# Moving one of the twelve per-chunk Y-spread copies from ScalarE to VectorE in the narrow-window sampling pipeline, with recounted semaphore waits

A Trainium2 kernel in raw Bass, reviewed for correctness before it was run.

## The reference

~~~python
import numpy as np
import jax
import jax.numpy as jnp
def _softmax(x, axis=-1):
    return jax.nn.softmax(x, axis=axis)
def _gelu(x):
    return jax.nn.gelu(x, approximate=True)
def _silu(x):
    return jax.nn.silu(x)
def _sigmoid(x):
    return jax.nn.sigmoid(x)
def _layernorm(x, axis=-1, eps=1e-05):
    m = jnp.mean(x, axis=axis, keepdims=True)
    v = jnp.var(x, axis=axis, keepdims=True)
    return (x - m) / jnp.sqrt(v + eps)
def _scatter_add(tgt, idx, src, axis=0):
    return tgt.at[idx].add(src)
def _segment_sum(src, seg, n):
    return jax.ops.segment_sum(src, seg, n)
kernel_name = 'mk_conv_preact_d1_conv_nchw64_r2_aed84a'
def setup_inputs(seed: int=0):
    np.random.seed(seed)
    _w = jnp.asarray
    def _rec_inputs():
        import jax
        import jax.numpy as jnp
        _gk = jax.random.key(seed)
        x = 7.22e-05 + 1 * jax.random.normal(jax.random.fold_in(_gk, 1), (8, 32, 64, 64), jnp.float32)
        return x
    x = _rec_inputs()
    def _L0_conv_setup():
        import jax, jax.numpy as jnp
        import numpy as np
        K = 3
        PAD = K // 2
        IN_C = 32
        OUT_C = 32
        B, H, W = (8, 64, 64)
        def _conv2d(x, w, b, pad):
            out = jax.lax.conv_general_dilated(x, w, window_strides=(1, 1), padding=[(pad, pad), (pad, pad)], dimension_numbers=('NCHW', 'OIHW', 'NCHW'))
            return out + b[None, :, None, None]
        def _deconv2d(x, w, b):
            w2 = jnp.flip(w, axis=(-2, -1)).transpose(1, 0, 2, 3)
            return _conv2d(x, w2, b, K - 1 - 1)
        def _bilinear_sample(x, py, px):
            Hh, Ww = (x.shape[-2], x.shape[-1])
            y0 = jnp.floor(py)
            x0 = jnp.floor(px)
            out = jnp.zeros((x.shape[0],) + py.shape, dtype=x.dtype)
            for dy in (0.0, 1.0):
                for dx in (0.0, 1.0):
                    yi = y0 + dy
                    xi = x0 + dx
                    wy = 1.0 - jnp.abs(py - yi)
                    wx = 1.0 - jnp.abs(px - xi)
                    valid = (yi >= 0) & (yi < Hh) & (xi >= 0) & (xi < Ww)
                    yc = jnp.clip(yi, 0, Hh - 1).astype(jnp.int32)
                    xc = jnp.clip(xi, 0, Ww - 1).astype(jnp.int32)
                    v = x[:, yc, xc]
                    out = out + v * (wy * wx * valid.astype(x.dtype))[None]
            return out
        def _deform_conv2d(x, offset, w, b):
            Bn, C, Hh, Ww = x.shape
            off = offset.reshape(Bn, K * K, 2, Hh, Ww)
            ky, kx = jnp.meshgrid(jnp.arange(K), jnp.arange(K), indexing='ij')
            base_y = (jnp.arange(Hh) - PAD)[None, :, None] + ky.reshape(-1, 1, 1)
            base_x = (jnp.arange(Ww) - PAD)[None, None, :] + kx.reshape(-1, 1, 1)
            py = base_y.astype(x.dtype) + off[:, :, 0]
            px = base_x.astype(x.dtype) + off[:, :, 1]
            sampled = jax.vmap(_bilinear_sample)(x, py, px)
            wk = w.reshape(w.shape[0], w.shape[1], -1)
            return jnp.einsum('bckhw,ock->bohw', sampled, wk) + b[None, :, None, None]
        def _block(x, dc_w, dc_b, of_w, of_b, dw, db):
            h = jax.nn.relu(_deconv2d(x, dc_w, dc_b))
            offset = _conv2d(h, of_w, of_b, PAD)
            return jax.nn.relu(_deform_conv2d(h, offset, dw, db))
        key = jax.random.key(seed)
        ks = jax.random.split(key, 8)
        s = 0.05
        return {'x': jax.random.normal(ks[0], (B, IN_C, H, W), jnp.float32), 'deconv_w': jax.random.normal(ks[1], (4, IN_C, 32, K, K), jnp.float32) * s, 'deconv_b': jnp.zeros((4, 32), jnp.float32), 'off_w': jax.random.normal(ks[2], (4, 2 * K * K, 32, K, K), jnp.float32) * s, 'off_b': jnp.zeros((4, 2 * K * K), jnp.float32), 'dcn_w': jax.random.normal(ks[3], (4, IN_C, 32, K, K), jnp.float32) * s, 'dcn_b': jnp.zeros((4, IN_C), jnp.float32), 'fin_off_w': jax.random.normal(ks[4], (2 * K * K, 2 * IN_C, K, K), jnp.float32) * s, 'fin_off_b': jnp.zeros((2 * K * K,), jnp.float32), 'fin_dcn_w': jax.random.normal(ks[5], (OUT_C, 2 * IN_C, K, K), jnp.float32) * s, 'fin_dcn_b': jnp.zeros((OUT_C,), jnp.float32)}
    _L0_conv_all = _L0_conv_setup()
    _L0_conv_in = {k: v for k, v in _L0_conv_all.items() if k in ('deconv_w', 'deconv_b', 'off_w', 'off_b', 'dcn_w', 'dcn_b', 'fin_off_w', 'fin_off_b', 'fin_dcn_w', 'fin_dcn_b')}
    del _L0_conv_all
    return {'x': x, 'L0_conv_deconv_w': _L0_conv_in['deconv_w'], 'L0_conv_deconv_b': _L0_conv_in['deconv_b'], 'L0_conv_off_w': _L0_conv_in['off_w'], 'L0_conv_off_b': _L0_conv_in['off_b'], 'L0_conv_dcn_w': _L0_conv_in['dcn_w'], 'L0_conv_dcn_b': _L0_conv_in['dcn_b'], 'L0_conv_fin_off_w': _L0_conv_in['fin_off_w'], 'L0_conv_fin_off_b': _L0_conv_in['fin_off_b'], 'L0_conv_fin_dcn_w': _L0_conv_in['fin_dcn_w'], 'L0_conv_fin_dcn_b': _L0_conv_in['fin_dcn_b']}
def reference(x, L0_conv_deconv_w, L0_conv_deconv_b, L0_conv_off_w, L0_conv_off_b, L0_conv_dcn_w, L0_conv_dcn_b, L0_conv_fin_off_w, L0_conv_fin_off_b, L0_conv_fin_dcn_w, L0_conv_fin_dcn_b):
    import jax
    import jax.numpy as jnp
    def _L0_conv_ref(x, deconv_w, deconv_b, off_w, off_b, dcn_w, dcn_b, fin_off_w, fin_off_b, fin_dcn_w, fin_dcn_b):
        import jax, jax.numpy as jnp
        import numpy as np
        K = 3
        PAD = K // 2
        IN_C = 32
        OUT_C = 32
        B, H, W = (8, 64, 64)
        def _conv2d(x, w, b, pad):
            out = jax.lax.conv_general_dilated(x, w, window_strides=(1, 1), padding=[(pad, pad), (pad, pad)], dimension_numbers=('NCHW', 'OIHW', 'NCHW'))
            return out + b[None, :, None, None]
        def _deconv2d(x, w, b):
            w2 = jnp.flip(w, axis=(-2, -1)).transpose(1, 0, 2, 3)
            return _conv2d(x, w2, b, K - 1 - 1)
        def _bilinear_sample(x, py, px):
            Hh, Ww = (x.shape[-2], x.shape[-1])
            y0 = jnp.floor(py)
            x0 = jnp.floor(px)
            out = jnp.zeros((x.shape[0],) + py.shape, dtype=x.dtype)
            for dy in (0.0, 1.0):
                for dx in (0.0, 1.0):
                    yi = y0 + dy
                    xi = x0 + dx
                    wy = 1.0 - jnp.abs(py - yi)
                    wx = 1.0 - jnp.abs(px - xi)
                    valid = (yi >= 0) & (yi < Hh) & (xi >= 0) & (xi < Ww)
                    yc = jnp.clip(yi, 0, Hh - 1).astype(jnp.int32)
                    xc = jnp.clip(xi, 0, Ww - 1).astype(jnp.int32)
                    v = x[:, yc, xc]
                    out = out + v * (wy * wx * valid.astype(x.dtype))[None]
            return out
        def _deform_conv2d(x, offset, w, b):
            Bn, C, Hh, Ww = x.shape
            off = offset.reshape(Bn, K * K, 2, Hh, Ww)
            ky, kx = jnp.meshgrid(jnp.arange(K), jnp.arange(K), indexing='ij')
            base_y = (jnp.arange(Hh) - PAD)[None, :, None] + ky.reshape(-1, 1, 1)
            base_x = (jnp.arange(Ww) - PAD)[None, None, :] + kx.reshape(-1, 1, 1)
            py = base_y.astype(x.dtype) + off[:, :, 0]
            px = base_x.astype(x.dtype) + off[:, :, 1]
            sampled = jax.vmap(_bilinear_sample)(x, py, px)
            wk = w.reshape(w.shape[0], w.shape[1], -1)
            return jnp.einsum('bckhw,ock->bohw', sampled, wk) + b[None, :, None, None]
        def _block(x, dc_w, dc_b, of_w, of_b, dw, db):
            h = jax.nn.relu(_deconv2d(x, dc_w, dc_b))
            offset = _conv2d(h, of_w, of_b, PAD)
            return jax.nn.relu(_deform_conv2d(h, offset, dw, db))
        in_module = x
        x = _block(x, deconv_w[0], deconv_b[0], off_w[0], off_b[0], dcn_w[0], dcn_b[0])
        in_prev = jnp.zeros_like(x)
        for i in range(1, 4):
            in_cur = x + in_prev
            x = _block(in_cur, deconv_w[i], deconv_b[i], off_w[i], off_b[i], dcn_w[i], dcn_b[i])
            in_prev = in_cur
        x_cat = jnp.concatenate((x, in_module), axis=1)
        offset = _conv2d(x_cat, fin_off_w, fin_off_b, PAD)
        return _deform_conv2d(x_cat, offset, fin_dcn_w, fin_dcn_b)
    def _gn(v, G=32, eps=1e-05):
        B_, C_, H_, W_ = v.shape
        g = v.reshape(B_, G, C_ // G, H_, W_)
        m = jnp.mean(g, axis=(2, 3, 4), keepdims=True)
        s = jnp.var(g, axis=(2, 3, 4), keepdims=True)
        return ((g - m) / jnp.sqrt(s + eps)).reshape(v.shape)
    def _ln_c(v, eps=1e-06):
        m = jnp.mean(v, axis=1, keepdims=True)
        s = jnp.var(v, axis=1, keepdims=True)
        return (v - m) / jnp.sqrt(s + eps)
    def _ln_t(v, eps=1e-05):
        m = jnp.mean(v, axis=-1, keepdims=True)
        s = jnp.var(v, axis=-1, keepdims=True)
        return (v - m) / jnp.sqrt(s + eps)
    def _to_tokens(v):
        B_, C_, H_, W_ = v.shape
        return v.reshape(B_, C_, H_ * W_).transpose(0, 2, 1)
    def _from_tokens(t, like):
        B_, C_, H_, W_ = like.shape
        return t.transpose(0, 2, 1).reshape(B_, C_, H_, W_)
    x = x + _L0_conv_ref(_gn(x), L0_conv_deconv_w, L0_conv_deconv_b, L0_conv_off_w, L0_conv_off_b, L0_conv_dcn_w, L0_conv_dcn_b, L0_conv_fin_off_w, L0_conv_fin_off_b, L0_conv_fin_dcn_w, L0_conv_fin_dcn_b)
    return x
_drawn_inputs = setup_inputs
def setup_inputs(seed=0):
    import zlib
    import numpy as np
    out = dict(_drawn_inputs(seed))
    spreads = {'L0_conv_deconv_b': (0.0, 0.1),
     'L0_conv_off_b': (0.0, 0.378),
     'L0_conv_dcn_b': (0.0, 0.1),
     'L0_conv_fin_off_b': (0.0, 0.1),
     'L0_conv_fin_dcn_b': (0.0, 0.1)}
    factors = {}
    for name, (base, spread) in spreads.items():
        noise = np.random.default_rng([zlib.crc32(name.encode()), seed]).standard_normal(out[name].shape)
        drawn = base * np.exp(spread * noise) if base else spread * noise
        out[name] = jnp.asarray(drawn.astype(out[name].dtype))
    for name, factor in factors.items():
        out[name] = (out[name] * factor).astype(out[name].dtype)
    return out
~~~

## The kernel before

This version passed the check below.

Parts that the change does not touch are left out, as marked.

~~~python
import itertools
import concourse.bass as bass
import numpy as np
from concourse import mybir
from contextlib import ExitStack
ACT = mybir.ActivationFunctionType
ALU = mybir.AluOpType
AX = mybir.AxisListType
F32 = mybir.dt.float32
F16 = mybir.dt.float16
I32 = mybir.dt.int32
LAYERS = 4
GROUPS = 2
IMG = 4
CH = 32
SIDE = 64
TAPS = 9
PIX = SIDE * SIDE
BLK = 4
COLS = 32
CPX = BLK * COLS
BANDS = SIDE // BLK
CHUNKS = 2 * BANDS
BLOCKS = COLS // BLK
BPX = BLK * BLK
MARGIN = 6
HP = SIDE + 2 * MARGIN
LANES = 4
LANE_COLS = HP // LANES
LANE = HP * LANE_COLS
XSIZE = (SIDE + 2) * HP
UNITS = 2
STRIPES = 4
UNIT_ROWS = 32
STRIPE_ROWS = 16
STRIPE = STRIPE_ROWS * COLS
ITEMS = UNITS * IMG
SHEETS = UNIT_ROWS * LANE_COLS
BANKFULS = (SHEETS + 127) // 128
OFF_SLOTS = 4
SCALE = 2048.0
BOUND0, BOUND1 = 10.0, 9.0
EPS = 1e-5
MAGIC = 12582912.0
BAND_SIZE = IMG * 2 * CH * CPX
AXIS = 16
class Shape:
    def __init__(self, kind, sources):
        self.kind, self.sources = kind, sources
        self.win = 11 if kind == 0 else 16
        self.tiles = 1 if kind == 0 else 2
        self.npos = self.win * self.win // self.tiles
        if kind == 0:
            self.lanes = [(0, 33 * j, 3 if j < 3 else 2) for j in range(LANES)]
        else:
            self.lanes = [(j // 2, 64 * (j % 2), 4) for j in range(LANES)]
        self.batches = 2 if kind == 1 else 1
        self.blocks = BLOCKS // self.batches
        self.px = CPX // self.batches
        self.ngr = 12
        self.size = 3 * self.px
        self.halves = 3 - sources
        self.taps = TAPS if sources == 2 else 5
        self.unit = self.taps * BPX
        units = [(w, pair) for w in range(self.blocks) for pair in range(2)]
        count = {4: 2, 8: 3, 16: 6}[self.blocks * sources]
        step = 2 // sources
        edges = [(len(units) // step * n + count - 1) // count * step for n in range(count + 1)]
        self.parts = [units[a:b] for a, b in zip(edges, edges[1:])]
        self.after = {2: [4, 9], 3: [4, 7, 10], 6: [2, 4, 6, 8, 10, 11]}[count]
        self.sum_after = 1
        ends = sorted({self.sum_after, *self.after, self.ngr - 1})
        self.runs = {g: range(e + 1, g + 1) for e, g in zip([-1, *ends], ends)}
        self.next_at = 0 if kind == 0 else self.after[0]
        self.lag = 3 - self.batches
        self.ps_uses = self.batches * count + 1
        self.smp_size = BLOCKS * 2 * self.unit
def build(nc, t):
    ctx = ExitStack()
    with ctx:
        def sb(name, shape, dt=F32):
            return ctx.enter_context(nc.sbuf_tensor(name, shape, dt))
        def sem(name):
            return ctx.enter_context(nc.semaphore(name))
        off_store = nc.dram_tensor("off_store", (BANDS, IMG, 2, CH, CPX), F32)
        ht_store = [nc.dram_tensor(f"ht_store{n}", (LANES, HP, LANE_COLS, n, 128), F32) for n in (1, 2)]
        Y_SLOTS, X_SLOTS = 3, 4
        X = sb("X", [128, GROUPS * XSIZE + 48])
        H = sb("H", [128, XSIZE + 48])
        A = sb("A", [128, 2, 36 * CPX])
        VT = sb("VT", [128, 2, 32 * 128])
        YC = sb("YC", [128, X_SLOTS, 3 * CPX])
        SMP = sb("SMP", [128, 2, 2 * TAPS * CPX])
        TMP = sb("TMP", [128, 2, CPX])
        HB = sb("HB", [128, 2, TAPS * CPX])
        DIST = sb("DIST", [128, TAPS * CPX])
        HL = sb("HL", [128, 2, 2, TAPS * CPX], F16)
        FOFF = sb("FOFF", [128, OFF_SLOTS, STRIPE])
        PXC = sb("PXC", [128, STRIPE])
        PXB = sb("PXB", [128, STRIPE])
        W = sb("W", [128, 2, TAPS * CH])
        CW = sb("CW", [128, TAPS * 64])
        REL = sb("REL", [128, 2, 128])
        SEL = sb("SEL", [128, 5, 128], F16)
        BIAS = sb("BIAS", [128, 3 * (LAYERS + 1)])
        CONST = sb("CONST", [128, LAYERS + 1 + 1 + 4 + 4])
        FAR = sb("FAR", [128, CPX + CHUNKS + 16])
        ST = sb("ST", [128, 64])
        FLAG = sb("FLAG", [128, 3], I32)
        IDENT = sb("IDENT", [128, 128])
        P = ctx.enter_context(nc.psum_tensor("P", [128, Y_SLOTS + X_SLOTS, 512], F32))
        PS = ctx.enter_context(nc.psum_tensor("PS", [128, 512], F32))
        HAT_BIAS = CONST[:, LAYERS + 1:LAYERS + 2]
        AXIS_MASK = CONST[:, LAYERS + 2:LAYERS + 6]
        LIMITS = CONST[:, LAYERS + 6:LAYERS + 10]
# ... lines 116 to 125 left out
        gn_root = sem("gn_root")
        final_loaded = sem("final_loaded")
        final_ready = sem("final_ready")
        x_back = sem("x_back")
        out_stored = sem("out_stored")
        bias_step = sem("bias_step")
        conv_full = sem("conv_full")
        conv_act = sem("conv_act")
        conv_dve = sem("conv_dve")
        ht_full = sem("ht_full")
        ht_copied = sem("ht_copied")
        ht_stored = sem("ht_stored")
        off_full = sem("off_full")
        off_ready = sem("off_ready")
        off_stored = [sem(f"off_stored{i}") for i in range(OFF_SLOTS)]
        range_done = sem("range_done")
        flag_step = sem("flag_step")
        hb_full = [sem(f"hb_full{i}") for i in range(2)]
        abs_done = sem("abs_done")
        clamp_done = sem("clamp_done")
        hat_step = sem("hat_step")
        hats_full = sem("hats_full")
        y_full = sem("y_full")
        y_ready = sem("y_ready")
        x_full = sem("x_full")
        product_done = sem("product_done")
        vt_full = [sem(f"vt_full{i}") for i in range(2)]
        ps_full = sem("ps_full")
        ps_free = sem("ps_free")
        res_done = sem("res_done")
        turn = sem("turn")
        stepwise = [conv_full, conv_act, conv_dve, ht_full, ht_copied, ht_stored, off_full, off_ready, *off_stored, range_done,
                    flag_step, *hb_full, abs_done, clamp_done, hat_step, hats_full, y_full, y_ready, x_full, product_done,
                    *vt_full, ps_full, ps_free, res_done, turn]
        credit = [(y_ready, Y_SLOTS), (product_done, X_SLOTS), (x_full, 1), (ps_full, 2), (ps_free, 1), (res_done, 2), (turn, 1)]
        def x_view(group, row, col, rows, cols):
            start = group * XSIZE + (row + 1) * HP + col + MARGIN
            return X[:, bass.ds(start, rows * HP)].rearrange("p (r c) -> p r c", c=HP)[:, :, 0:cols]
        def h_view(row, col, rows, cols):
            start = (row + 1) * HP + col + MARGIN
            return H[:, bass.ds(start, rows * HP)].rearrange("p (r c) -> p r c", c=HP)[:, :, 0:cols]
        def staged(sources, unit, n, count):
            width = 512 * sources
            return (A if unit == 0 else VT)[:, :, :].rearrange("p a b -> p (a b)")[0:count, width * n:width * (n + 1)]
        def sheet(unit, n):
            return SHEETS * unit + 128 * n, min(128, SHEETS - 128 * n)
        def out_view(group, row, col, cols):
            start = group * XSIZE + row * SIDE + col
            return X[:, bass.ds(start, BLK * SIDE)].rearrange("p (r c) -> p r c", c=SIDE)[:, :, 0:cols]
        def bank(n):
            return P[:, n, :] if n < Y_SLOTS + X_SLOTS else PS[:, :]
        def stripe_place(unit, j):
            return UNIT_ROWS * unit + STRIPE_ROWS * (j // 2), COLS * (j % 2)
        def vt_tile(sh, buf, tile, w):
            width = sh.sources * 128
            at = (tile * BLOCKS + w) * width
            return VT[0:sh.npos, buf, at:at + width].rearrange("p (i c) -> p i c", i=IMG)
        def smp_px(buf, sh, w, s, count):
            at = sh.unit * (w * 2 + s)
# ... lines 185 to 203 left out
        BARS = 3
# ... lines 205 to 213 left out
        def sampling(eng, bar_count, final, body, fallback, clears=False):
            barrier(eng, bar_count)
            kind = eng.value_load(FLAG[0:1, 0:1], min_val=0, max_val=2)
            sources = 2 if final else 1
            with eng.If(kind < 1):
                body(Shape(0, sources))
            with eng.Else():
                with eng.If(kind == 1):
# ... lines 222 to 234 left out
        WINDOWS = 16
        FAR_GROUPS = 12
        def turns(sh):
            T = dict(window=0, distance=1, clamp=2, high=3, low=4)
# ... lines 239 to 248 left out
        BEFORE = 3
# ... lines 250 to 254 left out
        def _(sp):
# ... lines 256 to 289 left out
            def load_offsets(band, half):
                for i in range(IMG):
                    for axis in range(2):
                        at = band * BAND_SIZE + (2 * i + half) * CH * CPX + AXIS * axis * CPX
                        src = bass.AP(off_store.ap().tensor, at, [[0, AXIS], [1, TAPS * CPX]])
                        q = CH * i + AXIS * axis
                        sp.dma_start(HB[q:q + AXIS, half, :], src).then_inc(hb_full[half], 16)
            def load_windows(sh, buf, corners):
                width = sh.sources * 128
                size = BLOCKS * width
                for corner, (tile, first, columns) in zip(corners, sh.lanes):
                    src = bass.AP(ht_store[sh.sources - 1].ap().tensor, corner, [[LANE_COLS * width, sh.win], [width, columns], [1, size]])
                    sp.dma_start(VT[first:first + sh.win * columns, buf, tile * size:(tile + 1) * size], src).then_inc(vt_full[buf], 16)
            def body_of(sh, later_loads, finish):
                width = sh.sources * 128
# ... lines 305 to 313 left out
                def next_offsets(c, band, half):
                    sp.wait_ge(abs_done, c - 1)
                    load_offsets(band, half)
                def next_windows(c, band, half):
# ... lines 318 to 332 left out
            def fallback(sh, later_loads, finish):
                T = turns(sh)
                later_loads()
                with sp.Fori(0, BANDS) as band:
                    for half in range(2):
                        c = 2 * band + half
                        sp.wait_ge(turn, turn_base(T, c))
                        if half == 0:
                            sp.wait_ge(hb_full[0], 32 * IMG)
                            sp.wait_ge(hb_full[1], 32 * IMG)
                        load_offsets(band, half)
                        wait_alone(sp, hb_full[half], 32 * IMG * (band + 2))
                        sp.sem_inc(turn, 1)
                        with sp.Fori(0, WINDOWS) as p:
# ... lines 347 to 393 left out
        def _(pe):
            pe.wait_ge(loaded, 16 * 7)
            def layer_start(layer, final):
                wait_alone(pe, conv_loaded, 16 * (layer + 1))
            def conv_tiles(bank0, unit, weights, view, first, last):
                for k in range(TAPS):
# ... lines 400 to 407 left out
            def transposes(bank0, s, unit, source, free=0):
                for n in range(BANKFULS):
                    use = (UNITS * s + unit) * BANKFULS + n
                    if n >= free:
                        pe.wait_ge(ht_copied, use - 3)
                    first, count = sheet(unit, n)
                    at = HP + LANES * first
# ... lines 415 to 419 left out
            def spread(sh, g, b, par, table, out, column=0):
                third, i = divmod(g, IMG)
                q = slice(CH * i, CH * (i + 1))
                for part in range(2):
                    hats = HL[q, part, par, 3 * CPX * third:3 * CPX * (third + 1)]
                    dst = P[0:sh.npos, out, column:column + sh.size]
                    if sh.kind == 1:
                        hats = hats.rearrange("p (k r c) -> p k r c", r=BLK, c=COLS)[:, :, :, 16 * b:16 * b + 16]
                        dst = dst.rearrange("p (k r c) -> p k r c", r=BLK, c=16)
                    mm = nc.tensor.matmul(dst, SEL[q, table, 0:sh.npos], hats, start=part == 0, stop=part == 1)
                return mm
            def sample(sh, a_buf, vt_buf, first, units, same_window=False):
                for v, (w, pair) in enumerate(units):
                    for n in range(sh.tiles):
                        a = (A[0:sh.npos, a_buf, :] if sh.kind < 2 else A[0:sh.npos, n, :])
                        if sh.kind < 2:
                            a = a[:, n * 36 * sh.px:(n + 1) * 36 * sh.px]
                        a = a.rearrange("p (k y x) -> p k y x", k=36, y=BLK)
                        at = BLK * w
                        vt = vt_tile(sh, vt_buf, n, 0 if same_window else first + w)
                        for i, h in itertools.product(range(2), range(sh.halves)):
                            img = 2 * pair + i
                            wide = CH * sh.sources
                            q = 64 * i + wide * h
                            tap = TAPS * img + 4 * h
# ... lines 445 to 449 left out
                return mm
            def deform(sh, smp):
                for k in range(sh.taps):
                    for pair in range(2):
                        rhs = SMP[:, smp, 0:sh.smp_size].rearrange("p (w s k a) -> p w s k a", s=2, k=sh.taps,
                                                                   a=BPX)[:, :, pair, k, :]
                        mm = nc.tensor.matmul(PS[64 * pair:64 * (pair + 1), 0:CPX], CW[:, 64 * k:64 * (k + 1)], rhs,
                                              start=k == 0, stop=k == sh.taps - 1)
                return mm
            def body_of(sh):
                nparts = len(sh.parts)
                y_table, x_tables = (0, [1]) if sh.kind == 0 else (4, [2, 3])
                def one_part(c, band, b, half, k):
                    use = b * nparts + k
                    pe.wait_ge(product_done, (c * sh.batches + b + 1) * sh.ngr + X_SLOTS)
                    if use == 0:
                        wait_alone(pe, vt_full[half], 16 * LANES * (band + 1))
                    pe.wait_ge(ps_free, c * sh.ps_uses + use + 1)
                    sample(sh, half if sh.kind == 0 else b, half, b * sh.blocks, sh.parts[k]).then_inc(ps_full, 1)
                def sums(c):
                    pe.wait_ge(ps_free, (c + 1) * sh.ps_uses)
                    deform(sh, 0).then_inc(ps_full, 1)
                def batch(c, b, half, prev, before):
                    def spread_y(g):
                        pe.wait_ge(y_ready, (c * sh.batches + b) * sh.ngr + g + 1)
                        spread(sh, g, b, half, y_table, g % Y_SLOTS).then_inc(y_full, 1)
                    def spread_x(g):
                        pe.wait_ge(product_done, (c * sh.batches + b) * sh.ngr + g + 1)
                        for tile, table in enumerate(x_tables):
                            mm = spread(sh, g, b, half, table, Y_SLOTS + g % X_SLOTS, sh.size * tile)
                        mm.then_inc(x_full, 1)
                    for g in range(sh.ngr):
                        if sh.kind == 0:
                            spread_y(g)
                            spread_x(g)
                        elif g in sh.runs:
                            for each in sh.runs[g]:
                                spread_y(each)
                            for each in sh.runs[g]:
                                spread_x(each)
                        if prev is not None:
                            pc, pband, pb, phalf = prev
                            if g in sh.after:
                                one_part(pc, pband, pb, phalf, sh.after.index(g))
                        if b == sh.batches - 1 and g == sh.sum_after and before >= sh.lag:
                            sums(c - sh.lag)
                def body(c, band, half, before, last):
                    wait_alone(pe, hats_full, c + 1)
                    for b in range(sh.batches):
                        if b > 0:
                            prev = (c, band, b - 1, half)
                        elif before == 0:
                            prev = None
                        else:
                            prev = (c - 1, band + half - 1, sh.batches - 1, 1 - half)
                        batch(c, b, half, prev, before)
                def tail():
                    if sh.lag == 2:
                        sums(CHUNKS - 2)
                    for k in range(nparts):
                        one_part(CHUNKS - 1, BANDS - 1, sh.batches - 1, 1, k)
                    sums(CHUNKS - 1)
                chunk_loop(pe, body, tail)
            def fallback(sh):
                T = turns(sh)
                with pe.Fori(0, CHUNKS) as c:
                    with pe.Fori(0, WINDOWS) as p:
                        base = turn_base(T, c, p)
                        for g in range(FAR_GROUPS):
                            pe.wait_ge(turn, base + T["spread", g])
                            spread(sh, g, 0, 0, 4, 0)
                            spread(sh, g, 0, 0, 2, 1)
                            spread(sh, g, 0, 0, 3, 2).then_inc(turn, 1)
                        for k in range(BLOCKS):
                            pe.wait_ge(turn, base + T["sample", k])
                            units = [(k, 0), (k, 1)]
                            sample(sh, 0, 0, 0, units, same_window=True).then_inc(turn, 1)
                    pe.wait_ge(turn, turn_base(T, c, WINDOWS))
                    deform(sh, 1).then_inc(turn, 1)
            def step(layer, group, bar_count, final):
                sources = 2 if final else 1
                def x_rows(row, col):
                    return x_view(group, row, col, STRIPE_ROWS, COLS)
                def h_rows(row, col):
                    return h_view(row, col, STRIPE_ROWS, COLS)
                x_rows_all = X[:, group * XSIZE:(group + 1) * XSIZE]
                if not final:
                    for unit in range(UNITS):
                        conv_tiles(IMG * unit, unit, W[:, 0, :], x_rows, True, True).then_inc(conv_full, 1)
                if final:
                    for half in range(UNITS):
                        transposes(4, 0, half, x_rows_all, free=0 if half else 4)
                    wait_alone(pe, final_ready, group + 1)
                    for half in range(UNITS):
                        transposes(4, 1, half, H)
                    for unit in range(UNITS):
                        if unit == 1:
                            wait_alone(pe, ht_copied, 2 * UNITS * BANKFULS)
                        conv_tiles(4 * unit, unit, W[:, 0, :], x_rows, True, False)
                        conv_tiles(4 * unit, unit, W[:, 1, :], h_rows, False, True).then_inc(off_full, 1)
                else:
                    pe.wait_ge(conv_act, 8)
                    pe.wait_ge(conv_dve, 8)
                    transposes(0, 0, 0, H, free=4)
                    wait_alone(pe, conv_act, 16)
                    wait_alone(pe, conv_dve, 16)
                    conv_tiles(4, 0, W[:, 1, :], h_rows, True, True).then_inc(off_full, 1)
                    wait_alone(pe, ht_copied, BANKFULS)
                    conv_tiles(0, 1, W[:, 1, :], h_rows, True, True).then_inc(off_full, 1)
                    wait_alone(pe, off_ready, IMG)
                    transposes(4, 0, 1, H, free=4)
                wait_alone(pe, sum_loaded, 16 * (layer + 1))
                sampling(pe, bar_count, final, body_of, fallback)
            each_step(pe, layer_start, step)
        @block.scalar
        def _(act):
            for g in range(GROUPS):
                act.wait_ge(gn_step, 1 + 4 * g + 3)
                nc.scalar.activation(norm(g, 2), norm(g, 1), ACT.Sqrt).then_inc(gn_root, 1)
            act.wait_ge(loaded, 16 * 7)
            def out_act(layer, sums, half, final):
                return nc.scalar.activation(TMP[:, half, :].rearrange("p (y w x) -> p y w x", y=BLK, w=BLOCKS),
                                            sums[:, 0:CPX].rearrange("p (w y x) -> p y w x", w=BLOCKS, y=BLK),
                                            ACT.Identity if final else ACT.Relu, bias=bias_of(layer, 1))
            def distance(band, half):
                wait_alone(act, hb_full[half], 32 * IMG * (band + 1))
                nc.scalar.activation(DIST[:, :], HB[:, half, :], ACT.Abs, bias=HAT_BIAS).then_inc(abs_done, 1)
            def body_of(sh, layer, final):
                nparts = len(sh.parts)
                def read_part(c, b, k):
                    use = b * nparts + k
                    w, s = sh.parts[k][0]
                    count = len(sh.parts[k])
                    act.wait_ge(ps_full, c * sh.ps_uses + use + 3)
                    nc.scalar.activation(smp_px(0, sh, b * sh.blocks + w, s, count), PS[:, 0:sh.unit * count],
                                         ACT.Copy).then_inc(ps_free, 1)
                def read_sum(c, half):
                    wait_alone(act, ps_full, (c + 1) * sh.ps_uses + 2)
                    wait_alone(act, res_done, c + 1)
                    out_act(layer, PS[:, :], half, final).then_inc(ps_free, 1)
                def next_distance(c, band, half):
                    wait_alone(act, hats_full, c)
                    distance(band, half)
                def body(c, band, half, before, last):
                    for b in range(sh.batches):
                        for g in range(sh.ngr):
                            n = (c * sh.batches + b) * sh.ngr + g
                            if sh.kind == 0 and g == sh.next_at and not last:
                                next_distance(c + 1, band + half, 1 - half)
                            act.wait_ge(y_full, n + 1)
                            act.wait_ge(product_done, n + 1)
                            nc.scalar.activation(YC[0:sh.npos, g % X_SLOTS, 0:sh.size], P[0:sh.npos, g % Y_SLOTS, 0:sh.size],
                                                 ACT.Copy).then_inc(y_ready, 1)
                            if sh.kind > 0 and b == 0 and g == sh.next_at and not last:
                                next_distance(c + 1, band + half, 1 - half)
                            if b > 0:
                                prev = (c, b - 1)
                            elif before == 0:
                                continue
                            else:
                                prev = (c - 1, sh.batches - 1)
                            if g in sh.after:
                                read_part(*prev, sh.after.index(g))
                            if b == sh.batches - 1 and g == sh.sum_after and before >= sh.lag:
                                read_sum(c - sh.lag, (half + sh.lag) % 2)
                def tail():
                    if sh.lag == 2:
                        read_sum(CHUNKS - 2, 0)
                    for k in range(nparts):
                        read_part(CHUNKS - 1, sh.batches - 1, k)
                    read_sum(CHUNKS - 1, 1)
                chunk_loop(act, body, tail)
            def fallback_of(sh, layer, final):
                T = turns(sh)
                with act.Fori(0, BANDS) as band:
                    for half in range(2):
                        c = 2 * band + half
                        with act.Fori(0, WINDOWS) as p:
                            base = turn_base(T, c, p)
                            wait_alone(act, turn, base + T["distance"])
                            nc.scalar.activation(DIST[:, :], HB[:, half, :], ACT.Abs,
                                                 bias=FAR[:, bass.ds(CPX + CHUNKS + p, 1)]).then_inc(turn, 1)
                            for g in range(FAR_GROUPS):
                                wait_alone(act, turn, base + T["keep", g])
                                nc.scalar.activation(YC[:, 0, 0:sh.size], P[:, 0, 0:sh.size], ACT.Copy).then_inc(turn, 1)
                            for k in range(BLOCKS):
                                wait_alone(act, turn, base + T["read", k])
                                nc.scalar.activation(smp_px(0, sh, k, 0, 2), PS[:, 0:2 * sh.unit], ACT.Copy).then_inc(turn, 1)
                        wait_alone(act, turn, turn_base(T, c, WINDOWS) + 1)
                        out_act(layer, PS[:, :], 0, final).then_inc(turn, 1)
            def step(layer, group, bar_count, final):
                def store_ht(unit, n):
                    sources = 2 if final else 1
                    first, count = sheet(unit, n)
                    width = sources * 128
                    act.wait_ge(ht_copied, (UNITS * (sources - 1) + unit) * BANKFULS + n + 1)
                    dst = bass.AP(ht_store[sources - 1].ap().tensor, (MARGIN * LANE_COLS + first) * width,
                                  [[width, count], [LANE * width, LANES], [1, width]])
                    act.dma_start(dst, staged(sources, unit, n, count).rearrange("p (t c) -> p t c", c=width)).then_inc(ht_stored, 16)
                def keep_transposes(s, unit):
                    for n in range(BANKFULS):
                        use = (UNITS * s + unit) * BANKFULS + n
                        _, count = sheet(unit, n)
                        sources = 2 if final else 1
                        slot = (4 if final else 4 * unit) + use % 4
                        act.wait_ge(ht_full, use + 1)
                        dst = staged(sources, unit, n, count).rearrange("p (l i s c) -> p s (l i) c", l=LANES, i=IMG, s=sources)
                        nc.scalar.activation(dst[:, s], bank(slot)[0:count, :].rearrange(
                            "p (l c) -> p l c", c=CH), ACT.Copy).then_inc(ht_copied, 1)
                if final:
                    for s in range(2):
# ... lines 661 to 665 left out
                else:
                    for unit in range(UNITS):
                        act.wait_ge(conv_full, unit + 1)
                        for j in range(STRIPES):
                            q = slice(CH * j, CH * (j + 1))
# ... lines 671 to 685 left out
        def _(dve):
# ... lines 687 to 692 left out
            last.then_inc(gn_step, 1)
            stats = YC[:, 0, 0:48].rearrange("p (a b) -> p a b", b=6)
            for g in range(GROUPS):
                done = 1 + 4 * g
# ... lines 697 to 728 left out
                return nc.vector.tensor_tensor(dst, x, y, ALU.mult)
            def clamp(c):
                dve.wait_ge(abs_done, c + 1)
                nc.vector.tensor_scalar(DIST[:, :], DIST[:, :], SCALE, SCALE, ALU.min, ALU.subtract).then_inc(clamp_done, 1)
            def body_of(sh, layer, group, final):
                nparts = len(sh.parts)
                def one_product(g, b, half):
                    third, i = divmod(g, IMG)
                    at = (i * TAPS + 3 * third) * sh.px
                    x = P[0:sh.npos, Y_SLOTS + g % X_SLOTS, 0:sh.tiles * sh.size].rearrange("p (n a) -> p n a", n=sh.tiles)
                    a = A[0:sh.npos, half if sh.kind == 0 else b, :].rearrange("p (n a) -> p n a", n=sh.tiles)
                    return product(sh, a[:, :, at:at + sh.size], x, YC[0:sh.npos, g % X_SLOTS:g % X_SLOTS + 1, 0:sh.size])
                def add_residual(c, band, half):
                    dve.wait_ge(ps_free, (c + 1) * sh.ps_uses + 1)
                    residual(layer, group, band, half, final).then_inc(res_done, 1)
                def body(c, band, half, before, last):
                    for b in range(sh.batches):
                        for g in range(sh.ngr):
                            n = (c * sh.batches + b) * sh.ngr + g
                            if g == 0 and before > 0:
                                if sh.batches == 1:
                                    wait_alone(dve, ps_full, (c - 1) * sh.ps_uses + 1)
                                else:
                                    wait_alone(dve, ps_full, (c - 1) * sh.ps_uses + (b + 1) * nparts + 2)
                            dve.wait_ge(y_ready, n + 1 + Y_SLOTS)
                            dve.wait_ge(x_full, n + 2)
                            one_product(g, b, half).then_inc(product_done, 1)
                            if b == 0 and g == sh.next_at + 1 and not last:
                                clamp(c + 1)
                            if before >= sh.lag and b == sh.batches - 1 and g == sh.sum_after + 2:
                                if sh.lag == 2:
                                    add_residual(c - 2, band - 1, half)
                                else:
                                    add_residual(c - 1, band + half - 1, 1 - half)
                def tail():
                    if sh.lag == 2:
                        add_residual(CHUNKS - 2, BANDS - 1, 0)
                    add_residual(CHUNKS - 1, BANDS - 1, 1)
                def input_back(c, band, half, before, last):
                    body(c, band, half, before, last)
                    if final and before == 0:
                        dve.wait_ge(x_back, 16 * group + 16)
                chunk_loop(dve, input_back, tail)
            def fallback_of(sh, layer, group, final):
                T = turns(sh)
                if final:
                    dve.wait_ge(x_back, 16 * group + 16)
                with dve.Fori(0, BANDS) as band:
                    for half in range(2):
# ... lines 778 to 785 left out
                        with dve.Fori(0, WINDOWS) as p:
# ... lines 787 to 793 left out
                            for g in range(FAR_GROUPS):
                                third, i = divmod(g, IMG)
                                at = (i * TAPS + 3 * third) * CPX
                                dve.wait_ge(turn, base + T["product", g])
                                product(sh, A[:, :, at:at + sh.size], P[:, 1:3, 0:sh.size], YC[:, 0:1, 0:sh.size]).then_inc(turn, 1)
                            dve.wait_ge(turn, base + T["add"])
                            nc.vector.tensor_tensor(SMP[:, 1, 0:sh.smp_size], SMP[:, 1, 0:sh.smp_size],
# ... lines 801 to 803 left out
            def step(layer, group, bar_count, final):
                if not final:
                    for unit in range(UNITS):
                        dve.wait_ge(conv_full, unit + 1)
# ... lines 808 to 830 left out
                def chained(count=1):
                    dve.wait_ge(flag_step, flag_count[0])
                def counted(instruction):
                    flag_count[0] += 1
                    instruction.then_inc(flag_step, 1)
                dve.wait_ge(range_done, ITEMS)
                counted(nc.vector.tensor_reduce(ST[:, 16:17], ST[:, 0:8], AX.X, ALU.max))
# ... lines 838 to 874 left out
        def _(pool):
            nc.gpsimd.memset(H[:, :], 0.0).then_inc(cleared, 1)
            pool.wait_ge(loaded, 16 * 7)
            def hats(c, half):
                wait_alone(pool, clamp_done, c + 1)
                nc.gpsimd.tensor_copy(HL[:, 0, half, :], DIST[:, :]).then_inc(hat_step, 1)
                wait_alone(pool, hat_step, c + 1)
                nc.gpsimd.tensor_tensor(HL[:, 1, half, :], DIST[:, :], HL[:, 0, half, :], ALU.subtract).then_inc(hats_full, 1)
            def body_of(sh):
                def body(c, band, half, before, last):
                    if before > 0:
                        wait_alone(pool, x_full, (c - 1) * sh.batches * sh.ngr + 1)
                        hats(c, half)
                chunk_loop(pool, body, lambda: None)
            def step(layer, group, bar_count, final):
                pool.wait_ge(flag_step, 4)
                nc.gpsimd.partition_all_reduce(ST[:, 24:28], ST[:, 20:24], 128,
                                               bass.bass_isa.ReduceOp.max).then_inc(flag_step, 1)
                hats(0, 0)
                sampling(pool, bar_count, final, body_of, lambda sh: None, clears=True)
# ... lines 895 to 929 left out
def kernel(**inputs):
# ... lines 931 to 933 left out
    L = LAYERS
# ... lines 935 to 940 left out
    def per_image(w):
        return np.tile(w.reshape(CH, TAPS * w.shape[2]), (IMG, 1))
# ... lines 943 to 957 left out
    for l in range(L + 1):
        dcn_b = a["dcn_b"][l] if l < L else a["fin_dcn_b"]
        off_b = a["off_b"][l] if l < L else a["fin_off_b"]
        if l < L:
            bias[l, :, 0] = np.tile(a["deconv_b"][l], IMG)
        bias[l, :, 1] = np.tile(dcn_b, IMG)
# ... lines 964 to 971 left out
    for name, v in arrays.items():
        v = np.ascontiguousarray(v)
        feed[f"{name}_dram"] = v
        t[name] = nc.dram_tensor(f"{name}_dram", v.shape, mybir.dt.from_np(v.dtype), kind="ExternalInput").ap()
    t["out"] = nc.dram_tensor("out_dram", a["x"].shape, F32, kind="ExternalOutput").ap()
# ... lines 977 to 979 left out
~~~

## The change

In the narrow-window path with one source, ScalarE copies all twelve Y spreads of a chunk from PSUM to `YC`. The change gives copy 6 to VectorE, which multiplies that slot by the X spread right afterwards, to take load off ScalarE. `copied()` recounts `y_ready` at eleven ScalarE copies a chunk, the new semaphore `dve_copied` orders VectorE's copy before its product, and TensorE uses `product_done` to learn that the bank VectorE read is free.

~~~diff
--- before.py
+++ after.py
@@ -71,11 +71,16 @@
         self.sum_after = 1
         ends = sorted({self.sum_after, *self.after, self.ngr - 1})
         self.runs = {g: range(e + 1, g + 1) for e, g in zip([-1, *ends], ends)}
         self.next_at = 0 if kind == 0 else self.after[0]
+        self.dve_copies = [6] if kind == 0 and sources == 1 else []
         self.lag = 3 - self.batches
         self.ps_uses = self.batches * count + 1
         self.smp_size = BLOCKS * 2 * self.unit
+    def copied(self, batch, g):
+        if g < 0:
+            batch, g = batch - 1, g + self.ngr
+        return batch * (self.ngr - len(self.dve_copies)) + len([k for k in range(g + 1) if k not in self.dve_copies])
 def build(nc, t):
     ctx = ExitStack()
     with ctx:
         def sb(name, shape, dt=F32):
@@ -146,17 +151,18 @@
         hat_step = sem("hat_step")
         hats_full = sem("hats_full")
         y_full = sem("y_full")
         y_ready = sem("y_ready")
+        dve_copied = sem("dve_copied")
         x_full = sem("x_full")
         product_done = sem("product_done")
         vt_full = [sem(f"vt_full{i}") for i in range(2)]
         ps_full = sem("ps_full")
         ps_free = sem("ps_free")
         res_done = sem("res_done")
         turn = sem("turn")
         stepwise = [conv_full, conv_act, conv_dve, ht_full, ht_copied, ht_stored, off_full, off_ready, *off_stored, range_done,
-                    flag_step, *hb_full, abs_done, clamp_done, hat_step, hats_full, y_full, y_ready, x_full, product_done,
+                    flag_step, *hb_full, abs_done, clamp_done, hat_step, hats_full, y_full, y_ready, dve_copied, x_full, product_done,
                     *vt_full, ps_full, ps_free, res_done, turn]
         credit = [(y_ready, Y_SLOTS), (product_done, X_SLOTS), (x_full, 1), (ps_full, 2), (ps_free, 1), (res_done, 2), (turn, 1)]
         def x_view(group, row, col, rows, cols):
             start = group * XSIZE + (row + 1) * HP + col + MARGIN
@@ -470,9 +476,12 @@
                     pe.wait_ge(ps_free, (c + 1) * sh.ps_uses)
                     deform(sh, 0).then_inc(ps_full, 1)
                 def batch(c, b, half, prev, before):
                     def spread_y(g):
-                        pe.wait_ge(y_ready, (c * sh.batches + b) * sh.ngr + g + 1)
+                        if (g - Y_SLOTS) % sh.ngr in sh.dve_copies:
+                            pe.wait_ge(product_done, (c * sh.batches + b) * sh.ngr + g - Y_SLOTS + 1 + X_SLOTS)
+                        else:
+                            pe.wait_ge(y_ready, sh.copied(c * sh.batches + b, g - Y_SLOTS) + Y_SLOTS)
                         spread(sh, g, b, half, y_table, g % Y_SLOTS).then_inc(y_full, 1)
                     def spread_x(g):
                         pe.wait_ge(product_done, (c * sh.batches + b) * sh.ngr + g + 1)
                         for tile, table in enumerate(x_tables):
@@ -595,12 +604,13 @@
                         for g in range(sh.ngr):
                             n = (c * sh.batches + b) * sh.ngr + g
                             if sh.kind == 0 and g == sh.next_at and not last:
                                 next_distance(c + 1, band + half, 1 - half)
-                            act.wait_ge(y_full, n + 1)
-                            act.wait_ge(product_done, n + 1)
-                            nc.scalar.activation(YC[0:sh.npos, g % X_SLOTS, 0:sh.size], P[0:sh.npos, g % Y_SLOTS, 0:sh.size],
-                                                 ACT.Copy).then_inc(y_ready, 1)
+                            if g not in sh.dve_copies:
+                                act.wait_ge(y_full, n + 1)
+                                act.wait_ge(product_done, n + 1)
+                                nc.scalar.activation(YC[0:sh.npos, g % X_SLOTS, 0:sh.size], P[0:sh.npos, g % Y_SLOTS, 0:sh.size],
+                                                     ACT.Copy).then_inc(y_ready, 1)
                             if sh.kind > 0 and b == 0 and g == sh.next_at and not last:
                                 next_distance(c + 1, band + half, 1 - half)
                             if b > 0:
                                 prev = (c, b - 1)
@@ -749,9 +759,15 @@
                                 if sh.batches == 1:
                                     wait_alone(dve, ps_full, (c - 1) * sh.ps_uses + 1)
                                 else:
                                     wait_alone(dve, ps_full, (c - 1) * sh.ps_uses + (b + 1) * nparts + 2)
-                            dve.wait_ge(y_ready, n + 1 + Y_SLOTS)
+                            if g in sh.dve_copies:
+                                dve.wait_ge(y_full, n + 1)
+                                nc.vector.tensor_copy(YC[0:sh.npos, g % X_SLOTS, 0:sh.size],
+                                                      P[0:sh.npos, g % Y_SLOTS, 0:sh.size]).then_inc(dve_copied, 1)
+                                dve.wait_ge(dve_copied, c + 1)
+                            else:
+                                dve.wait_ge(y_ready, sh.copied(c * sh.batches + b, g) + Y_SLOTS)
                             dve.wait_ge(x_full, n + 2)
                             one_product(g, b, half).then_inc(product_done, 1)
                             if b == 0 and g == sh.next_at + 1 and not last:
                                 clamp(c + 1)
~~~

## The check

The check is the build for the chip, then a run in the instruction-level simulator with its race detector on. The run must end, and the outputs must be finite and agree with the reference within bounds. The ways it can end:

A. it passes
B. a data race: two accesses to the same memory (SBUF, PSUM or DRAM) that nothing orders, a PSUM bank conflict among them
C. a semaphore race: a wait that different increments can meet, or an increment or clear that is not ordered with a wait and can change what the wait sees
D. deadlock or hang: instructions wait on each other for ever, whether the build finds the cycle, the simulator stops, or the run times out
E. NaN or inf turns up in an output or on the way
F. wrong values: finite, but they differ from the reference by more than the check allows
G. a read of memory that was never written or still holds another tile's data, or an access out of bounds
H. the build refuses the kernel: no space, an operand or instruction that the hardware rules do not allow, or a check of the builder such as low-precision accumulation
I. the chip stops the program with an error

## The review, before the run

**Scope.** `dve_copies` is `[6]` only for kind 0 with one source, where `batches` is 1 and `ngr` is 12. Elsewhere it is empty. Then `copied(B, g) + 3` is 12B+g+4 on VectorE and `copied(B, g-3) + 3` is 12B+g+1 on TensorE, which are the old values. The negative branch gives 12(B-1)+(g+10)+3, the same number.

**`y_ready` counts.** ScalarE increments 11 times a chunk, and the credit is 3.
- TensorE at g=0, 1, 2 waits for 11(c-1)+12, +13 and +14. In chunk 0 these are 1, 2 and 3, which the credit meets. Later they mean copies 9, 10 and 11 of the previous chunk.
- g=3..8 wait for ScalarE copies 0..5, and g=10 and 11 for copies 7 and 8. `copied` skips 6 correctly.
- VectorE at g=7 waits for 11c+7+3, which is copies 0..5 and 7. Correct.

**Y bank 0 (g=0, 3, 6, 9).** Spread 9 overwrites the bank VectorE read for 6. Its wait is `product_done` >= 12c+11. With a credit of 4 that means product 6 is complete. Product 6 follows `dve.wait_ge(dve_copied, c + 1)`, so the copy has read the bank. VectorE reads spread 6 only after `y_full` >= 12c+7, so no bank is shared in flight.

**`YC` slot 2 (g=2, 6, 10).**
- ScalarE copy 2 to VectorE copy 6: product 2 already waited on `y_ready` for copy 2.
- VectorE copy 6 to product 6: ordered by `dve_copied`, one increment a chunk against c+1.
- Product 6 to ScalarE copy 10: `act.wait_ge(product_done, n + 1)` is 12c+11, so product 6 is done.
- Product 2 (read) to VectorE copy 6 (write): this place deserves the least trust. ScalarE used to wait for product 2, and VectorE has no such wait. Through TensorE, spread X 5 proves only product 1 (12c+6 less 4). The `x_full` wait that would prove product 2 stands after the copy. The order is therefore VectorE program order, with products 3, 4 and 5 between. The Trainium skill's VectorE page describes an in-order engine whose unsafe same-engine case is a read after a write. An older read before a later write is sound on that engine. A detector that demands a semaphore for every same-engine pair would object.

**Deadlock.** Copy 6 needs spread Y 6, which needs ScalarE copy 3 and, earlier in TensorE's order, product 1. Product 6 needs spread X 6, which needs product 2. Spread Y 9 needs product 6, whose inputs TensorE has already issued. ScalarE skips g=6 and reaches copy 7, which needs product 3. Parts come at g=4, 7 and 10, so skipping 6 drops no `read_part`. No cycle appears.

**Semaphores.** Apart from the credits, `y_ready` is still incremented only by ScalarE, `product_done` and `dve_copied` only by VectorE, and `y_full` only by TensorE. `dve_copied` is in `stepwise`, so it is cleared with the others, and VectorE waits for its last increment itself. A left-out wait on `y_ready` that still counts twelve would hang. The visible waits are all converted, and nothing shown suggests another.

**Build.** `tensor_copy` from PSUM has one PSUM input and fp32 on both sides, with shape 121 by 384 on each. Expressions such as `(batch - 1) * 11` resemble the existing `(c - 1) * sh.ps_uses + 1`. Product 6 stands behind two waits, as before.

**Values.** An fp32 copy on VectorE gives the same data as a ScalarE `Copy`. All 384 columns over 121 partitions are written before product 6 reads them, so there is no uninitialised read.

**Other users.** The `A` buffer is still guarded by `ps_full`, and `HL` by `x_full`. Neither depended on copy 6.

A 0.67, B 0.17, C 0.03, D 0.05, E 0.01, F 0.02, G 0.01, H 0.03, I 0.01.

Forecast: A

## The result

The version failed with a data race.

~~~text
RaceCondition: Single-core race (core 0)
WRITE(YC) without proper synchronization with prior op READ(YC) which is DVE instruction #95, but this WRITE is only synchronized with DVE instructions through #93.
Prior Instruction I-26272 : DVE TensorTensor wait:S[x_full]>=4 out=[dt.float32@A_set+2304:[[9216, 121], [1, 384]]] in=[dt.float32@P_set+2560:[[3584, 121], [1, 384]], dt.float32@YC_set+768:[[1536, 121], [1, 384]]] op=AluOpType.mult  update:S[product_done]++1
Current Instruction I-26283 : DVE TensorCopy wait:S[y_full]>=7 out=[dt.float32@YC_set+768:[[1536, 121], [1, 384]]] in=[dt.float32@P_set:[[3584, 121], [1, 384]]]  update:S[dve_copied]++1
~~~

## The repair

A later version passed the same check. Against the failing version:

~~~diff
--- before.py
+++ after.py
@@ -755,19 +755,20 @@
                     for b in range(sh.batches):
                         for g in range(sh.ngr):
                             n = (c * sh.batches + b) * sh.ngr + g
                             if g == 0 and before > 0:
                                 if sh.batches == 1:
                                     wait_alone(dve, ps_full, (c - 1) * sh.ps_uses + 1)
                                 else:
                                     wait_alone(dve, ps_full, (c - 1) * sh.ps_uses + (b + 1) * nparts + 2)
                             if g in sh.dve_copies:
-                                dve.wait_ge(y_full, n + 1)
+                                wait_alone(dve, y_full, n + 1)
+                                dve.wait_ge(product_done, n + 1)
                                 nc.vector.tensor_copy(YC[0:sh.npos, g % X_SLOTS, 0:sh.size],
                                                       P[0:sh.npos, g % Y_SLOTS, 0:sh.size]).then_inc(dve_copied, 1)
                                 dve.wait_ge(dve_copied, c + 1)
                             else:
                                 dve.wait_ge(y_ready, sh.copied(c * sh.batches + b, g) + Y_SLOTS)
                             dve.wait_ge(x_full, n + 2)
                             one_product(g, b, half).then_inc(product_done, 1)
                             if b == 0 and g == sh.next_at + 1 and not last:
                                 clamp(c + 1)
~~~

## Why

**The fault.** VectorE's new copy overwrites a `YC` slot that an earlier VectorE product reads, and no semaphore wait shows that the product has finished.

Both instructions in the message can be counted out.
- The copy waits `S[y_full]>=7`. `dve.wait_ge(y_full, n + 1)` gives n = 6, so this is chunk 0, g=6. It writes `YC_set+768`, and 768 = 2 × 384 is slot 6 % 4 = 2.
- The prior product waits `S[x_full]>=4`. `dve.wait_ge(x_full, n + 2)` gives n = 2, so this is product 2 of chunk 0. It reads the same slot 2, together with `P_set+2560`, which is bank 5 (3 + 2).

Before the change ScalarE made copy 6, behind `act.wait_ge(product_done, n + 1)`. With n = 6 and a credit of 4 on `product_done`, that wait required three finished products: 0, 1 and 2. The change moved the copy to VectorE and dropped the wait. In its place stands only `dve.wait_ge(y_full, n + 1)`.

Every chain that reaches the copy proves less.
- Through `y_full` >= 7, TensorE has issued spread Y 6. Before that came spread X 5, behind `product_done` >= 6. Less the credit of 4, that is products 0 and 1.
- Product 5, earlier on VectorE, waited `x_full` >= 7, which is spread X 5 again.
- Product 5 also waited `y_ready` >= 9, which is ScalarE copy 5. That copy waited `product_done` >= 6, again products 0 and 1.

This agrees with "only synchronized with DVE instructions through #93". If the tool counts only data instructions, #93 is product 1, #94 is `clamp(1)`, which runs after product 1 because `next_at` is 0, and #95 is product 2.

The wait that would have covered product 2 comes too late. `dve.wait_ge(x_full, n + 2)` at g=6 asks for spread X 6, and that spread waits for `product_done` >= 7. But it stands after the copy. `dve.wait_ge(dve_copied, c + 1)` also stands after the copy: it orders the copy before product 6, not product 2 before the copy.

The `y_full`, `x_full` and `product_done` counts shift by 12 in each later chunk and `y_ready` by 11, so by the code shown the same gap would recur there; the run stopped in chunk 0.

**The repair.** `dve.wait_ge(product_done, n + 1)` before the `tensor_copy` is the cure. It asks for 7, which is products 0, 1 and 2 finished, so product 2's read of slot 2 ends before the copy writes. This is the count ScalarE's copy used. It adds a real ordering and does not merely hide the report. It cannot hang, because product 2 is earlier in VectorE's own stream.

Changing `dve.wait_ge(y_full, n + 1)` to `wait_alone(dve, y_full, n + 1)` leaves the awaited value alone and supplies no order against product 2. The name suggests that the wait becomes an instruction of its own so that the next wait can ride on the copy, but the body of `wait_alone` is left out.

**Not settled.** Whether the repair would pass with a plain `dve.wait_ge` on `y_full` is not shown. Moving the `x_full` wait ahead of the copy would supply the same order by the count above; not run.

## On a chip

Nothing shown measures harm on a chip. The Trainium skill's VectorE page reports stale data for a same-engine read after a write with no semaphore, and none once one other VectorE op stands between; this is a write after a read with products 3, 4 and 5 between, so harm looks unlikely. The same page denies that the pipeline flush is a data-visibility fence, so safety is not established either.

## The review in hindsight

The review found the exact pair, called it the place that deserves the least trust and gave the right count ("spread X 5 proves only product 1"). It even noted that the `x_full` wait "stands after the copy". It then chose A, with B at 0.17.

The step that went wrong is "An older read before a later write is sound on that engine." Between two instructions, the skill page cited for it reports stale data only for the read-after-write case and does not say that the opposite order is safe. The check was also a simulator with its race detector on, and, as the message shows, the question for it was whether a semaphore path exists; the review had just concluded that none does. "A detector that demands a semaphore for every same-engine pair would object" pointed at the answer for this VectorE pair, though the message does not show it for every same-engine pair; it was left as an aside.

Two lines in the diff pointed the same way. The removed ScalarE path carried `act.wait_ge(product_done, n + 1)`, whose job nothing took over. And `dve.wait_ge(dve_copied, c + 1)` has VectorE waiting on its own semaphore, so the change itself does not rely on program order between copy 6 and product 6.

## What to carry to other kernels

When work moves from one engine to another, list every wait the old engine made and find what replaces each, including the wait that frees a slot for reuse. If the old reader now sits on the same engine as the new writer, do not count on program order: it was not enough for this race detector, even with three products between. Subtract the credit from each awaited count to see which instruction is proven finished. A wait placed after the write does not help.
